# A change to a kernel

A Trainium2 kernel in raw Bass. Each change is traced through the code before it is run; then its result is given, and at the end why.

## The inputs

The reference program's inputs, by name, type and shape:

~~~text
L0_attn_hidden_states: float32 [4, 512, 128]
L0_attn_Wq: float32 [128, 128]
L0_attn_bq: float32 [128]
L0_attn_Wk: float32 [128, 128]
L0_attn_bk: float32 [128]
L0_attn_Wv: float32 [128, 128]
L0_attn_bv: float32 [128]
L0_attn_Wo: float32 [128, 128]
L0_attn_bo: float32 [128]
L0_attn_Weq: float32 [128, 128]
L0_attn_beq: float32 [128]
L0_attn_Wek: float32 [128, 128]
L0_attn_bek: float32 [128]
L0_attn_amp_w: float32 [16, 128]
L0_attn_amp_b: float32 [16]
L0_attn_ph_w: float32 [16, 128]
L0_attn_ph_b: float32 [16]
L0_attn_mix_w: float32 [16, 8, 8]
L0_attn_mix_b: float32 [16, 8]
L0_attn_ln_g: float32 [128]
L0_attn_ln_b: float32 [128]
L0_ffn_kernel: bfloat16 [128, 128]
L0_ffn_input_scale: float32 [1]
L0_ffn_kernel_scale: float32 [1]
L0_ffn_bias: bfloat16 [128]
~~~

## The kernel

This version passes the check below. Parts that the changes do not touch are left out, as marked.

~~~python
import concourse.bass as bass
from concourse import mybir
from contextlib import ExitStack
import math
fp32 = mybir.dt.float32
bf16 = mybir.dt.bfloat16
u32 = mybir.dt.uint32
ALU = mybir.AluOpType
ACT = mybir.ActivationFunctionType
B, S, D, H = 4, 512, 128, 16
HD = D // H
P = 128
NT = S // P
GH = 4
NG = H // GH
CH = 8
R = 2 * HD
TERMS = 6
KR = TERMS * R
MP = 3
SUP, DECAY, ENT, EPS = 0.3, 0.1, 0.5, 1e-5
SCALE = 1.0 / math.sqrt(HD)
NEG = -3.0e38
GROUPS = ((0, 3), (3 * R, 2), (5 * R, 1))
def attention_block(nc, hs, hsT, wqk, bqk, fac_q, fac_k, wv, wv_nat, mixbd, bv_col, mixb, wap, bap,
# ... lines 26 to 28 left out
    with ctx:
        def sb(name, shape, dt=fp32):
            return ctx.enter_context(nc.sbuf_tensor(name, shape, dt))
        def pb(name):
            return ctx.enter_context(nc.psum_tensor(name, [P, 512], fp32))
        def sem(name):
            return ctx.enter_context(nc.semaphore(name))
        hsT_sb = sb("hsT_sb", [P, B * S])
        hs_sb = sb("hs_sb", [P, B * NT, D])
        wqk_sb = sb("wqk_sb", [P, 4, P])
        bqk_sb = sb("bqk_sb", [P, 4])
        fac_sb = [sb("facq_sb", [P, 2, S]), sb("fack_sb", [P, 2, S])]
# ... lines 41 to 43 left out
        wo_sb = sb("wo_sb", [P, D])
        bo_sb = sb("bo_sb", [P, D])
        g_sb = sb("g_sb", [P, D])
        b_sb = sb("b_sb", [P, D])
        kern_sb = sb("kern_sb", [P, D], bf16)
        kq_sb = sb("kq_sb", [P, D], bf16)
        sc_sb = sb("sc_sb", [P, 2])
        rs_sb = sb("rs_sb", [P, 2])
        ss_sb = sb("ss_sb", [P, 1])
        fb_sb = sb("fb_sb", [P, D], bf16)
        id_sb = sb("id_sb", [P, P])
        idb_sb = sb("idb_sb", [P, P], bf16)
        fix_sb = sb("fix_sb", [P, P])
        km_sb = sb("km_sb", [P, 2])
        neghalf = sb("neghalf", [P, NT])
        halfpi = sb("halfpi", [P, 1])
        proj = sb("proj", [P, S])
        faced = sb("faced", [P, 2, S])
        parts = sb("parts", [P, 3, 2, S], bf16)
        Qst = sb("Qst", [P, NG, 2, GH, S], bf16)
        Kst = sb("Kst", [P, NG, 2, GH, S], bf16)
        Kd = sb("Kd", [P, 2, 2, S], bf16)
        fixed_all = sb("fixed", [P, NT * (S + P)])
        R_all = sb("R_sb", [P, 2, NT * (S + P)])
# ... lines 68 to 72 left out
        PT = sb("PT", [P, 2, GH, S])
        V = sb("V", [P, B * NT, H, HD])
        Vst = sb("Vst", [P, 2, NT, GH, 32])
        CT = sb("CT", [P, NG, S])
# ... lines 77 to 79 left out
        scored = [by_tile(R_all[:, i, :]) for i in range(2)]
        scored_diag = [on_diagonal(R_all[:, i, :]) for i in range(2)]
        mpart = lambda i: mparts[:, i * GH * NT:(i + 1) * GH * NT]
        early = PT[:, :, :, :].rearrange("p a b c -> p (a b c)")
        at = [0]
        def lent(n):
            at[0] += n
            return early[:, at[0] - n:at[0]]
# ... lines 88 to 92 left out
        VS = Rm[:, :, :, :, :].rearrange("p a b c d -> p (a b c d)").rearrange("p (i n) -> p i n", n=2 * D)
# ... lines 94 to 107 left out
        SB = [pb(f"SB{i}") for i in range(3)]
        EB = pb("EB")
        ST = [pb("ST0"), pb("ST1")]
        CB = pb("CB")
        MB = pb("MB")
        VP = [CB, SB[2]]
        MBh = MB[:, :].bitcast(bf16)
        in_first = sem("in_first")
        in_rest = sem("in_rest")
        const_set = sem("const_set")
        proj_ready = sem("proj_ready")
        proj_copied = sem("proj_copied")
        faced_ready = sem("faced_ready")
        hi_ready = sem("hi_ready")
        left_ready = sem("left_ready")
        mid_ready = sem("mid_ready")
        parts_ready = sem("parts_ready")
        parts_stored = sem("parts_stored")
        stacks_in = [sem(f"stacks_in{i}") for i in range(NG)]
# ... lines 127 to 150 left out
        k_dve = sem("k_dve")
        out_done = sem("out_done")
        passed = sem("passed")
        PE_C, DVE_C, POOL_C, ACT_C = 8, 59, 9, 2
        LAG = 6
        MAXIMA_AT = (0, 2)
        CONTEXT_AT = [(3, 0), (3, 2), (4, 0), (5, 3)]
        NORMED_AT, OUTPUT_AT, QUANTIZED_AT, FFN_AT = (6, 2), (7, 1), (13, 3), (14, 1)
        def hold(eng, s, value):
            if isinstance(value, int):
                if value > 0:
                    eng.wait_ge(s, value)
            else:
                eng.wait_ge(s, value)
        def hold_apart(eng, s, value):
            hold(eng, s, value)
            if not isinstance(value, int):
                eng.sem_inc(passed, 1)
        block = ctx.enter_context(nc.Block())
        NFIRST, NREST = 6, 19
        @block.sync
        def _(sp):
            def take(s, dst, src):
                sp.dma_start(dst, src).then_inc(s, 16)
            sp.sem_inc(out_done, 16)
            take(in_first, wqk_sb[:, :, :], wqk)
            take(in_first, hsT_sb[:, :], hsT)
            take(in_first, bqk_sb[:, :], bqk)
            take(in_first, fac_sb[0][:, :, :], fac_q)
            take(in_first, fac_sb[1][:, :, :], fac_k)
            take(in_first, id_sb[:, :], ident)
            take(in_rest, wap_sb[:, :], wap)
            take(in_rest, wvn_sb[:, :], wv_nat)
            take(in_rest, mix_sb[:, :], mixbd)
            take(in_rest, wv_sb[:, 0:D], wv)
            take(in_rest, bvc_sb[:, :], bv_col)
            take(in_rest, bap_sb[:, :], bap.partition_broadcast(P))
            take(in_rest, bvv_sb[:, 0:D], bv_row.partition_broadcast(P))
            take(in_rest, bvv_sb[:, D:2 * D], mixb.partition_broadcast(P))
            take(in_rest, fix_sb[:, :], diagfix)
            take(in_rest, km_sb[:, :], kmask)
            take(in_rest, hs_sb[:, :, :], hs.rearrange("(i p) d -> p i d", p=P))
            take(in_rest, wo_sb[:, :], wo)
            take(in_rest, bo_sb[:, :], bo.partition_broadcast(P))
            take(in_rest, g_sb[:, :], ln_g.partition_broadcast(P))
            take(in_rest, b_sb[:, :], ln_b.partition_broadcast(P))
            take(in_rest, kern_sb[:, :], kern)
            take(in_rest, fb_sb[:, :], fbias.partition_broadcast(P))
            take(in_rest, sc_sb[:, 0:1], s_in.partition_broadcast(P))
            take(in_rest, sc_sb[:, 1:2], s_k.partition_broadcast(P))
            def store_parts(b, k):
                hold_apart(sp, parts_ready, 4 * b + (k + 1))
                dst = scratch[b, k % 2, k // 2].rearrange("p f r h n -> (r h) (p f) n")
                sp.dma_start(dst, parts[:, :, :, :].rearrange("p a f n -> p (a f) n")).then_inc(parts_stored, 16)
            def load_stacks(b, c):
                bb, g = (b, c) if c < NG else (b + 1, c - NG)
                hold_apart(sp, st_ready, 64 * b + 16 * (c - 3))
                hold_apart(sp, parts_stored, 64 * bb + (32 * (g // 2) + 32))
                for side, st_ in ((0, Qst), (1, Kst)):
                    for f in range(2):
                        src = scratch[bb, side, g // 2, :, f, :, 4 * (g % 2):4 * (g % 2) + 4, :]\
                            .rearrange("p r h n -> r p (h n)")
                        for row, n in GROUPS:
                            part = 3 - n
                            if side == 0:
                                from_ = src[:, part:part + 1, :].broadcast_to([R, n, GH * S])
                            else:
                                from_ = src[:, 0:n, :]
                            sp.dma_start(st_[row:row + n * R, g, f, :, :].rearrange("p j n -> p (j n)"), from_)\
                                .then_inc(stacks_in[g], 16)
            for k in range(4):
                store_parts(0, k)
                if k == 1:
                    load_stacks(0, 0)
                    load_stacks(0, 1)
            load_stacks(0, 2)
            def write_out(b):
                hold_apart(sp, c_dve, DVE_C * b + DVE_C)
                sp.dma_start(out[b].rearrange("(t p) d -> p t d", p=P), x1[:, :, :]).then_inc(out_done, 16)
            def body(b, first=False, last=False):
                for c in range(NG):
                    if not last:
                        store_parts(b + 1, c)
                    if not last or c == 0:
                        load_stacks(b, c + 3)
                if not first:
                    write_out(b - 1)
# ... lines 238 to 241 left out
            write_out(B - 1)
            sp.wait_ge(out_done, 16 * B + 16)
        @block.tensor
        def _(pe):
            mm = nc.tensor.matmul
            def project(b, k, wait_sem, wait_value):
                hold(pe, wait_sem, wait_value)
                mm(MB[:, :], wqk_sb[:, k, :], hsT_sb[:, bass.ds(b * S, S)] if not isinstance(b, int)
                   else hsT_sb[:, b * S:b * S + S], start=True, stop=True).then_inc(proj_ready, 1)
            def entangled(b, c, j):
                g = c % NG
                if j == 0:
                    hold(pe, stacks_in[g], (12 * 16) * b + (12 * 16) * (1 + c // NG))
                hold(pe, kd_ready, 32 * b + (8 * c + 2 * j + 2))
                hold(pe, fixed_ready, 16 * b + (4 * c + j))
                for t in range(NT):
                    tile = slice(t * P, t * P + P)
                    e = mm(EB[:, tile], Qst[0:KR, g, 0, j, tile], Kd[0:KR, j % 2, 1, tile], start=True, stop=True)
                e.then_inc(e_ready, 1)
            def scores(b, c, j, t):
                g = c % NG
                tile = slice(t * P, t * P + P)
                i = 4 * j + t
                hold(pe, r_ready, 64 * b + (16 * c + (i - 2 if i else 0)))
                bank = SB[i % 3]
                s = mm(bank[:, tile], Qst[0:KR, g, 0, j, tile], Kd[0:KR, j % 2, 0, tile], start=True, stop=True)
                if t > 0:
                    s = mm(bank[:, 0:t * P], Qst[0:KR, g, 0, j, tile], Kst[0:KR, g, 0, j, 0:t * P],
                           start=True, stop=True)
                if t < NT - 1:
                    s = mm(bank[:, (t + 1) * P:S], Qst[0:KR, g, 1, j, tile],
                           Kst[0:KR, g, 1, j, (t + 1) * P:S], start=True, stop=True)
                s.then_inc(s_ready, 1)
            KM = KR + MP
            def scores_t(b, c, t, j):
                g = c % NG
                if t == 0 and j == 0:
                    hold(pe, mrows_in, 128 * b + 32 * (c + 1))
                    hold(pe, rm_ready, 16 * b + 4 * (c + 1))
                tile = slice(t * P, t * P + P)
                hold(pe, exp_ready, 64 * b + (16 * c + 4 * t + j - 1))
                bank = ST[j % 2]
# ... lines 284 to 300 left out
            def maxima_t(b, c, first):
                hold(pe, msplit, 16 * b + 4 * (c + 1))
                if first and c == 0:
                    hold(pe, proj_copied, 4)
                if not first and c in (1, 2):
                    hold(pe, c_dve, DVE_C * (b - 1) + (6, 9)[c - 1])
                mm(MBh[:, 0:P], mparts[:, :], idb_sb[:, :],
                   start=True, stop=True, is_transpose=True).then_inc(mt_ready, 1)
            def ending(b, slot, i):
                n = lambda x: PE_C * b + x
                after_dve = lambda x: hold(pe, c_dve, DVE_C * b + x)
                if (slot, i) in CONTEXT_AT:
                    t = CONTEXT_AT.index((slot, i))
                    if t == 0:
                        hold(pe, ct_copied, 4 * b + 4)
                    if t > 0:
                        after_dve(2 * t)
                    for g in range(NG):
                        m = mm(MB[:, g * P:g * P + P], CT[:, g, t * P:t * P + P], id_sb[:, :],
                               start=True, stop=True, is_transpose=True)
                    m.then_inc(c_pe, 1)
                if (slot, i) == NORMED_AT:
                    after_dve(8)
                    for t in range(NT):
                        m = mm(MB[:, t * P:t * P + P], cn[:, t, :], id_sb[:, :], start=True, stop=True, is_transpose=True)
                    m.then_inc(c_pe, 1)
                if (slot, i) == OUTPUT_AT:
                    hold(pe, c_act, ACT_C * b + 1)
                    for t in range(NT):
                        m = mm(MB[:, t * P:t * P + P], cnT[:, t * P:t * P + P], wo_sb[:, :], start=True, stop=True)
                    m.then_inc(c_pe, 1)
                if (slot, i) == QUANTIZED_AT:
                    after_dve(44)
                    for t in range(NT):
                        m = mm(MBh[:, t * P:t * P + P], xq[:, t, :], idb_sb[:, :], start=True, stop=True, is_transpose=True)
                    m.then_inc(c_pe, 1)
                if (slot, i) == (15, 3):
                    after_dve(45)
                if (slot, i) == FFN_AT:
                    hold(pe, c_act, ACT_C * b + 2)
                    for t in range(NT):
                        m = mm(MB[:, t * P:t * P + P], xqT[:, t * P:t * P + P], kq_sb[:, :], start=True, stop=True)
                    m.then_inc(c_pe, 1)
            pe.wait_ge(in_rest, 16 * NREST)
            mm(ST[0][:, 0:D], wvn_sb[:, :], mix_sb[:, :], start=True, stop=True)
            pe.wait_ge(vprep, 1)
            mm(ST[0][:, D:2 * D], bvb_sb[:, :], mix_sb[:, :], start=True, stop=True).then_inc(vp_ready, 1)
            pe.wait_ge(in_first, 16 * NFIRST)
            for k in range(4):
                project(0, k, proj_copied, k)
            for i in range(B * NT):
                m = mm(ST[1][:, i * 2 * H:(i + 1) * 2 * H], hsT_sb[:, i * P:i * P + P], wap_sb[:, :],
                       start=True, stop=True)
            m.then_inc(vp_ready, 1)
            pe.wait_ge(vprep, 3)
            for i in range(B * NT // 2):
                hold(pe, vp_copied, i - 1)
                for h_ in range(2):
                    m = mm(VP[i % 2][:, h_ * 2 * D:(h_ + 1) * 2 * D],
                           hsT_sb[:, (2 * i + h_) * P:(2 * i + h_ + 1) * P], wv_sb[:, :], start=True, stop=True)
                m.then_inc(vp_ready, 1)
            entangled(0, 0, 0)
            for j in range(GH):
                for t in range(NT):
                    scores(0, 0, j, t)
                    if j == 0 and t == 1:
                        hold(pe, vp_copied, B * NT // 2)
                    if t == 3:
                        entangled(0, (j + 1) // GH, (j + 1) % GH)
            pe.wait_ge(vprep, 4)
            def step(b, c, t, first, last):
                for i in range(NT):
                    if not (last and c == NG - 1):
                        scores(b, c + 1, t, i)
                    n_ = 4 * (c + 1) + t + 1
                    if i == 3 and not (last and n_ >= H):
                        entangled(b, n_ // 4, n_ % 4)
                    k = 4 * t + i - LAG
                    if not (first and c == 0 and k < 0):
                        scores_t(b, c - (k < 0), k % 16 // 4, k % 4)
                    if i == 0 and not (first and c == 0 and t < 3):
                        contexts(b, c - (t < 3), (t - 3) % NT)
                    if (t, i) == MAXIMA_AT:
                        maxima_t(b, c, first)
                    if (t, i) == (1, 0) and not last:
                        project(b + 1, c, mt_copied, 4 * b + (c + 1))
                    if (t, i) == (1, 3) and not last:
                        hold(pe, proj_copied, 4 * b + (c + 5))
                    if not first:
                        ending(b - 1, 4 * c + t, i)
            def body(b, first=False, last=False):
                for c in range(NG):
                    for t in range(NT):
                        step(b, c, t, first, last)
# ... lines 395 to 406 left out
                    ending(B - 1, slot, i)
        @block.scalar
        def _(act):
            def copy_proj(b, k):
                hold(act, proj_ready, 4 * b + (k + 1))
                hold(act, faced_ready, 4 * b + k)
                nc.scalar.activation(proj[:, :], MB[:, :], ACT.Identity, bias=bqk_sb[:, k:k + 1])\
                    .then_inc(proj_copied, 1)
            def cast_hi(b, k):
                hold(act, faced_ready, 4 * b + (k + 1))
                hold(act, parts_stored, 64 * b + 16 * k)
                nc.scalar.activation(parts[:, 0, :, :], faced[:, :, :], ACT.Copy).then_inc(hi_ready, 1)
            def cast_mid(b, k):
                hold(act, left_ready, 4 * b + (k + 1))
                nc.scalar.activation(parts[:, 1, :, :], faced[:, :, :], ACT.Copy).then_inc(mid_ready, 1)
            def place_maxima(b, c):
                hold(act, mt_copied, 4 * b + (c + 1))
                for f in range(2):
                    act.dma_start(Qst[KR:KR + MP, c, f, :, :].rearrange("p j n -> p (j n)"), mrows[:, :])\
                        .then_inc(mrows_in, 16)
# ... lines 427 to 436 left out
            def ending(b, slot):
                if slot == 7:
                    hold(act, c_pe, PE_C * b + 5)
                    nc.scalar.activation(cnT[:, :], MB[:, :], ACT.Copy).then_inc(c_act, 1)
                if slot == 14:
                    hold(act, c_pe, PE_C * b + 7)
                    nc.scalar.activation(xqT[:, :], MBh[:, 0:S], ACT.Copy).then_inc(c_act, 1)
            act.wait_ge(in_first, 16 * NFIRST)
            for k in range(4):
                copy_proj(0, k)
                cast_hi(0, k)
                cast_mid(0, k)
            act.wait_ge(vprep, 4)
            co = lambda i: co_sb[:, i, :].rearrange("p (i h) -> p i h", h=H)
            nc.scalar.activation(co(0), ap_sb[:, :, 0:H], ACT.Exp, scale=-1.0).then_inc(vact, 1)
            nc.scalar.activation(co(1), ap_sb[:, :, H:2 * H], ACT.Tanh).then_inc(vact, 1)
            act.wait_ge(vact, 2)
            nc.scalar.activation(co_sb[:, 2, :], co_sb[:, 1, :], ACT.Sin, scale=math.pi).then_inc(vact, 1)
            act.wait_ge(const_set, 2)
            act.wait_ge(vprep, 5)
            nc.scalar.activation(co_sb[:, 3, :], co_sb[:, 3, :], ACT.Sin, scale=-math.pi, bias=halfpi[:, :])\
                .then_inc(vact, 1)
            def body(b, first=False, last=False):
                for c in range(NG):
                    for t in range(NT):
                        if not first:
                            ending(b - 1, 4 * c + t)
                        for j in range(GH):
                            k = 4 * t + j - LAG
                            if not (first and c == 0 and k < 0):
                                exps(b, c - (k < 0), k % 16 // 4, k % 4)
                            if (t, j) == (2, 1) and not (first and c == 0):
                                copy_contexts(b, c - 1)
                            if (t, j) == (0, 2):
                                place_maxima(b, c)
                            if not last and (t, j) == (1, 0):
                                copy_proj(b + 1, c)
                            if not last and (t, j) == (2, 0):
                                cast_hi(b + 1, c)
                            if not last and (t, j) == (3, 0):
                                cast_mid(b + 1, c)
# ... lines 478 to 487 left out
        def _(pool):
            pool.memset(neghalf[:, :], -0.5).then_inc(const_set, 1)
            pool.memset(halfpi[:, :], math.pi / 2).then_inc(const_set, 1)
            pool.memset(Vst[:, :, :, :, :], 0.0).then_inc(const_set, 1)
            pool.wait_ge(const_set, 3)
            pool.memset(Vst[:, :, :, :, HD:HD + 1], 1.0).then_inc(const_set, 1)
            pool.wait_ge(const_set, 4)
            pool.memset(Kst[KR:KR + MP, :, :, :, :], 1.0).then_inc(const_set, 1)
            pool.wait_ge(in_first, 16 * NFIRST)
            pool.wait_ge(const_set, 5)
            def split(b, k, step):
              if step == 0:
                hold(pool, proj_copied, 4 * b + (k + 1))
                hold(pool, parts_ready, 4 * b + k)
                both = proj[:, :].unsqueeze(1).broadcast_to([P, 2, S])
                nc.gpsimd.tensor_tensor(faced[:, :, :], both, fac_sb[k % 2][:, :, :], ALU.mult)\
                    .then_inc(faced_ready, 1)
              if step == 1:
                hold(pool, hi_ready, 4 * b + (k + 1))
                nc.gpsimd.tensor_tensor(faced[:, :, :], faced[:, :, :], parts[:, 0, :, :], ALU.subtract)\
                    .then_inc(left_ready, 1)
              if step == 2:
                hold(pool, mid_ready, 4 * b + (k + 1))
                nc.gpsimd.tensor_tensor(parts[:, 2, :, :], faced[:, :, :], parts[:, 1, :, :], ALU.subtract)\
                    .then_inc(parts_ready, 1)
            def less_maxima(b, c, j):
                g = c % NG
                hold(pool, r_ready, 16 * (4 * b) + (16 * c + 4 * j + 4))
                hold(pool, st_ready, 16 * (4 * b) + 16 * (c - 1))
                m = mx[:, g % 2, NT * j:NT * j + NT].unsqueeze(2).broadcast_to([P, NT, P])
                nc.gpsimd.tensor_tensor(Rm[:, g % 2, j, :, :], scored_diag[j % 2], m, ALU.subtract).then_inc(rm_ready, 1)
# ... lines 519 to 525 left out
            def ending(b, slot):
                def reciprocal_root(before, n):
                    hold_apart(pool, c_dve, DVE_C * b + before)
                    pool.tensor_scalar(ve[:, :], mv[:, :, 1], EPS, None, ALU.add).then_inc(c_pool, 1)
                    hold(pool, c_pool, POOL_C * b + n)
                    nc.gpsimd.tensor_tensor(rstd[:, :], ve[:, :], neghalf[:, :], ALU.pow).then_inc(c_pool, 1)
                rows = lambda x: x[:, :].unsqueeze(1).broadcast_to([P, NT, D])
                if slot == 8:
                    reciprocal_root(18, 1)
                if slot == 10:
                    hold(pool, c_dve, DVE_C * b + 22)
                    nc.gpsimd.tensor_tensor(x1[:, :, :], x1[:, :, :], rows(g_sb), ALU.mult).then_inc(c_pool, 1)
                    hold(pool, c_pool, POOL_C * b + 3)
                    nc.gpsimd.tensor_tensor(x1[:, :, :], x1[:, :, :], rows(b_sb), ALU.add).then_inc(c_pool, 1)
                    hold_apart(pool, c_pool, POOL_C * b + 4)
                    h_ = hs_sb[:, b * NT:b * NT + NT, :] if isinstance(b, int) else hs_sb[:, bass.ds(b * NT, NT), :]
                    nc.gpsimd.tensor_tensor(x1[:, :, :], x1[:, :, :], h_, ALU.add).then_inc(c_pool, 1)
                if slot == 11:
                    reciprocal_root(30, 6)
                if slot == 15:
                    reciprocal_root(55, 8)
            for k in range(4):
                for step in range(3):
                    split(0, k, step)
            pool.wait_ge(v_mixed, 1)
            for j in range(GH):
                less_maxima(0, 0, j)
            def body(b, first=False, last=False):
                for c in range(NG):
                    for j in range(GH):
                        if not first:
                            ending(b - 1, 4 * c + j)
                        if j == 0:
                            place_values(b, c)
                            if not last:
                                split(b + 1, c, 0)
                        if not (last and c == NG - 1):
                            less_maxima(b, c + 1, j)
                        if j in (1, 2) and not last:
                            split(b + 1, c, j)
# ... lines 566 to 572 left out
        def _(dve):
            v = nc.vector
            bc = lambda x, n=NT: x[:, :].unsqueeze(1).broadcast_to([P, n, D])
            v.memset(fixed_all[:, :], 0.0).then_inc(k_dve, 1)
            v.memset(mparts[:, :], 0.0).then_inc(k_dve, 1)
            dve.wait_ge(in_rest, 16 * NREST)
            dve.wait_ge(in_first, 16 * NFIRST)
            v.tensor_copy(idb_sb[:, :], id_sb[:, :]).then_inc(k_dve, 1)
            v.tensor_copy(bvb_sb[:, :], bvc_sb[:, 0:1].broadcast_to([P, P])).then_inc(vprep, 1)
            dve.wait_ge(vp_ready, 1)
            v.tensor_copy(wv_sb[:, D:2 * D], ST[0][:, 0:D]).then_inc(vprep, 1)
            v.tensor_tensor(bvv_sb[:, D:2 * D], bvv_sb[:, D:2 * D], ST[0][:, D:2 * D], ALU.add).then_inc(vprep, 1)
            dve.wait_ge(vp_ready, 2)
            v.tensor_tensor(ap_sb[:, :, :], ST[1][:, :].rearrange("p (i n) -> p i n", n=2 * H),
# ... lines 587 to 594 left out
            def link(ins):
                chain[0] += 1
                ins.then_inc(vprep, 1)
                dve.wait_ge(vprep, chain[0])
# ... lines 599 to 607 left out
            NI = B * NT
# ... lines 609 to 612 left out
            link(v.tensor_tensor(val, val, V[:, :, :, :], ALU.add))
            v.tensor_tensor(V[:, :, :, 1:HD], sup[:, :, :, 0:HD - 1], fac(2, HD - 1), ALU.mult).then_inc(vprep, 1)
            chain[0] += 1
            link(v.tensor_tensor(V[:, :, :, 0:1], sup[:, :, :, HD - 1:HD], fac(2, 1), ALU.mult))
            v.tensor_tensor(V[:, :, :, :], val, V[:, :, :, :], ALU.add).then_inc(v_mixed, 1)
            kk = [3]
            def klink(ins):
                kk[0] += 1
                ins.then_inc(k_dve, 1)
                dve.wait_ge(k_dve, kk[0])
            klink(v.reciprocal(rs_sb[:, :], sc_sb[:, :]))
            klink(v.tensor_tensor(ss_sb[:, :], sc_sb[:, 0:1], sc_sb[:, 1:2], ALU.mult))
            def quantize(dst, src, a, t1, t2, scale, step, part=(0, 9), n=None, base=0, settle=None):
                if n is not None and part[0] > 0:
                    n[0] = base + part[0]
                    settle()
                bits = lambda x: x.bitcast(u32)
                for k in range(*part):
                    if k == 0:
                        step(v.tensor_scalar(a, src, scale, None, ALU.mult))
                    if k == 1:
                        step(v.tensor_scalar(bits(t1), bits(a), 0x7F800000, None, ALU.bitwise_and))
                    if k == 2:
                        step(v.tensor_scalar(t1, t1, 2.0 ** -6, 1.5 * 2.0 ** 20, ALU.max, ALU.mult))
                    if k == 3:
                        step(v.tensor_tensor(a, a, t1, ALU.add))
                    if k == 4:
                        step(v.tensor_tensor(a, a, t1, ALU.subtract))
                    if k == 5:
                        step(v.tensor_tensor(t1, a, a, ALU.mult))
                    if k == 6:
                        step(v.tensor_scalar(t1, t1, 448.0 ** 2, 3e38, ALU.is_gt, ALU.mult))
                    if k == 7:
                        step(v.tensor_scalar(t1, t1, 3e38, 0.0, ALU.mult, ALU.mult))
                    if k == 8:
                        step(v.tensor_tensor(dst, a, t1, ALU.add))
            QUANTIZE_AT = ((0, 2), (2, 5), (5, 7), (7, 9))
            quantize(kq_sb[:, :], kern_sb[:, :], q1[:, 0, :], q2[:, 0, :], None, rs_sb[:, 1:2], klink)
            NK = kk[0]
            def k_stacks(b, c, j):
                g = c % NG
                if j == 0:
                    hold(dve, stacks_in[g], (12 * 16) * b + (12 * 16) * (1 + c // NG))
                hold(dve, s_ready, 64 * b + (16 * c + 4 * j - 4))
                for s in range(2):
                    v.tensor_scalar(Kd[0:KR, j % 2, s, :], Kst[0:KR, g, 0, j, :], km_sb[0:KR, s:s + 1], None, ALU.mult)\
                        .then_inc(kd_ready, 1)
# ... lines 660 to 694 left out
                def step(ins, chained=True):
                    n[0] += 1
                    ins.then_inc(c_dve, 1)
                    if chained:
                        settle()
                def settle():
                    hold_apart(dve, c_dve, done(n[0]))
# ... lines 702 to 778 left out
            def body(b, first=False, last=False):
                for c in range(NG):
                    more = not (last and c == NG - 1)
                    for j in range(GH):
                        n_ = 4 * (c + 1) + j + 1
                        if more:
                            fix_diagonal(b, c + 1, j)
                        for t in range(NT):
                            if more:
                                complete(b, c + 1, j, t)
                            if j == 0 and t == 1:
                                copy_maxima(b, c)
                            if t == 1 and not (last and n_ >= H):
                                k_stacks(b, n_ // 4, n_ % 4)
                            if not first:
                                ending(b - 1, 4 * c + j, t)
                    if more:
                        split_maxima(b, c + 1)
# ... lines 797 to 803 left out
def _constants(np):
# ... lines 805 to 811 left out
    diagfix = np.where(q >= k, 1.0, np.exp(-2 * DECAY * (k - q)))
    kmask = np.zeros((P, 2))
    for row, n in GROUPS:
        for i in range(n * R):
            kmask[row + i, i // n // HD] = 1
    return {"fac_q": fac_q, "fac_k": fac_k, "ident": np.eye(P), "diagfix": diagfix, "kmask": kmask}
def kernel(**inputs):
    import numpy as np
    import concourse.bacc as _bacc
    from concourse.bass_utils import run_bass_kernel_spmd as _run
    a = {n.removeprefix("L0_"): np.asarray(x) for n, x in inputs.items()}
    w = {n.removeprefix("attn_"): x for n, x in a.items()}
    f32 = np.float32
    tokens = w["hidden_states"].reshape(B * S, D)
    def chunked(x, kind):
        return x.reshape(H // CH, CH, HD, *x.shape[1:]).swapaxes(1, 2)
    def rows(plain, entangled):
        x = np.concatenate([chunked(plain, 0), chunked(entangled, 1)], axis=1)
        return x.reshape(H // CH, P, *x.shape[3:])
    wq, wk = rows(w["Wq"], w["Weq"]), rows(w["Wk"], w["Wek"])
    bq, bk = rows(w["bq"], w["beq"]), rows(w["bk"], w["bek"])
    mixbd = np.zeros((H, HD, H, HD), f32)
    for h in range(H):
        mixbd[h, :, h, :] = w["mix_w"][h].T
    arrays = {
        "hs": tokens, "hsT": tokens.T,
        "wqk": np.stack([wq[0], wk[0], wq[1], wk[1]]).transpose(2, 0, 1),
        "bqk": np.stack([bq[0], bk[0], bq[1], bk[1]]).T,
        "wv": w["Wv"].T, "wv_nat": w["Wv"], "mixbd": mixbd.reshape(D, D), "bv_col": w["bv"].reshape(D, 1),
        "mixb": w["mix_b"].reshape(D), "wap": np.concatenate([w["amp_w"], w["ph_w"]]).T,
        "bap": np.concatenate([w["amp_b"], w["ph_b"]]), "bv_row": w["bv"], "wo": w["Wo"].T, "bo": w["bo"],
        "ln_g": w["ln_g"], "ln_b": w["ln_b"], "kern": w["ffn_kernel"], "s_in": w["ffn_input_scale"],
        "s_k": w["ffn_kernel_scale"], "fbias": w["ffn_bias"],
    }
    arrays.update({n: x.astype(f32) for n, x in _constants(np).items()})
    arrays = {f"in_{n}": np.ascontiguousarray(x) for n, x in arrays.items()}
    nc = _bacc.Bacc("TRN2", target_bir_lowering=False, num_devices=1)
    args = {n.removeprefix("in_"): nc.dram_tensor(n, x.shape, mybir.dt.from_np(x.dtype), kind="ExternalInput").ap()
            for n, x in arrays.items()}
    scratch = nc.dram_tensor("stacks", (B, 2, H // CH, 3, 2, R, CH, S), bf16, kind="Internal").ap()
    out = nc.dram_tensor("out", (B, S, D), fp32, kind="ExternalOutput").ap()
    attention_block(nc, scratch=scratch, out=out, **args)
    r = _run(nc, [arrays], core_ids=[0])
    return r.results[0]["out"]
~~~

## The check

Each version is built for the chip and then run in the instruction-level simulator with its race detector on. The run must end, and the outputs must be finite and agree with the reference within bounds. A version can fail by a data race, a semaphore race, a deadlock, NaN or inf, wrong values, a read of memory that it has not written, or a refusal by the build. The simulator fills memory that was never written with NaN and refuses most reads of bytes that still belong to an earlier tile.

## Change 1, to the kernel above

~~~diff
--- before.py
+++ after.py
@@ -59,7 +59,7 @@
         halfpi = sb("halfpi", [P, 1])
         proj = sb("proj", [P, S])
         faced = sb("faced", [P, 2, S])
-        parts = sb("parts", [P, 3, 2, S], bf16)
+        parts = sb("parts", [P, 2, 3, S], bf16)
         Qst = sb("Qst", [P, NG, 2, GH, S], bf16)
         Kst = sb("Kst", [P, NG, 2, GH, S], bf16)
         Kd = sb("Kd", [P, 2, 2, S], bf16)
@@ -80,6 +80,10 @@
         scored = [by_tile(R_all[:, i, :]) for i in range(2)]
         scored_diag = [on_diagonal(R_all[:, i, :]) for i in range(2)]
         mpart = lambda i: mparts[:, i * GH * NT:(i + 1) * GH * NT]
+        R_flat = R_all[:, :, :].rearrange("p a b -> p (a b)")
+        faced_early = R_flat[:, 0:2 * S].rearrange("p (f n) -> p f n", f=2)
+        parts_early = [R_flat[:, (2 + 3 * i) * S:(5 + 3 * i) * S].bitcast(bf16).rearrange("p (f a n) -> p f a n", f=2, a=3)
+                       for i in range(2)]
         early = PT[:, :, :, :].rearrange("p a b c -> p (a b c)")
         at = [0]
         def lent(n):
@@ -114,6 +118,11 @@
         MBh = MB[:, :].bitcast(bf16)
         in_first = sem("in_first")
         in_rest = sem("in_rest")
+        in_late = sem("in_late")
+        ones_set = sem("ones_set")
+        early_ready = sem("early_ready")
+        early_split = sem("early_split")
+        early_stored = sem("early_stored")
         const_set = sem("const_set")
         proj_ready = sem("proj_ready")
         proj_copied = sem("proj_copied")
@@ -156,6 +165,8 @@
         MAXIMA_AT = (0, 2)
         CONTEXT_AT = [(3, 0), (3, 2), (4, 0), (5, 3)]
         NORMED_AT, OUTPUT_AT, QUANTIZED_AT, FFN_AT = (6, 2), (7, 1), (13, 3), (14, 1)
+        def piece(b, k):
+            return 4 * b + (k - 1)
         def hold(eng, s, value):
             if isinstance(value, int):
                 if value > 0:
@@ -167,19 +178,20 @@
             if not isinstance(value, int):
                 eng.sem_inc(passed, 1)
         block = ctx.enter_context(nc.Block())
-        NFIRST, NREST = 6, 19
+        NFIRST, NREST, NLATE = 5, 10, 12
+        LOADS = 8
         @block.sync
         def _(sp):
             def take(s, dst, src):
                 sp.dma_start(dst, src).then_inc(s, 16)
             sp.sem_inc(out_done, 16)
             take(in_first, wqk_sb[:, :, :], wqk)
-            take(in_first, hsT_sb[:, :], hsT)
+            take(in_first, hsT_sb[:, 0:S], hsT[:, 0:S])
             take(in_first, bqk_sb[:, :], bqk)
             take(in_first, fac_sb[0][:, :, :], fac_q)
             take(in_first, fac_sb[1][:, :, :], fac_k)
-            take(in_first, id_sb[:, :], ident)
             take(in_rest, wap_sb[:, :], wap)
+            take(in_rest, hsT_sb[:, S:B * S], hsT[:, S:B * S])
             take(in_rest, wvn_sb[:, :], wv_nat)
             take(in_rest, mix_sb[:, :], mixbd)
             take(in_rest, wv_sb[:, 0:D], wv)
@@ -187,42 +199,54 @@
             take(in_rest, bap_sb[:, :], bap.partition_broadcast(P))
             take(in_rest, bvv_sb[:, 0:D], bv_row.partition_broadcast(P))
             take(in_rest, bvv_sb[:, D:2 * D], mixb.partition_broadcast(P))
-            take(in_rest, fix_sb[:, :], diagfix)
             take(in_rest, km_sb[:, :], kmask)
-            take(in_rest, hs_sb[:, :, :], hs.rearrange("(i p) d -> p i d", p=P))
-            take(in_rest, wo_sb[:, :], wo)
-            take(in_rest, bo_sb[:, :], bo.partition_broadcast(P))
-            take(in_rest, g_sb[:, :], ln_g.partition_broadcast(P))
-            take(in_rest, b_sb[:, :], ln_b.partition_broadcast(P))
-            take(in_rest, kern_sb[:, :], kern)
-            take(in_rest, fb_sb[:, :], fbias.partition_broadcast(P))
-            take(in_rest, sc_sb[:, 0:1], s_in.partition_broadcast(P))
-            take(in_rest, sc_sb[:, 1:2], s_k.partition_broadcast(P))
+            def take_late():
+                take(in_late, fix_sb[:, :], diagfix)
+                take(in_late, id_sb[:, :], ident)
+                take(in_late, kern_sb[:, :], kern)
+                take(in_late, sc_sb[:, 0:1], s_in.partition_broadcast(P))
+                take(in_late, sc_sb[:, 1:2], s_k.partition_broadcast(P))
+                for h_ in range(2):
+                    take(in_late, hs_sb[:, h_ * 8:h_ * 8 + 8, :], hs.rearrange("(i p) d -> p i d", p=P)[:, h_ * 8:h_ * 8 + 8, :])
+                take(in_late, wo_sb[:, :], wo)
+                take(in_late, bo_sb[:, :], bo.partition_broadcast(P))
+                take(in_late, g_sb[:, :], ln_g.partition_broadcast(P))
+                take(in_late, b_sb[:, :], ln_b.partition_broadcast(P))
+                take(in_late, fb_sb[:, :], fbias.partition_broadcast(P))
+            def store(what, b, k, s):
+                sp.dma_start(scratch[b, k % 2, k // 2].rearrange("f p r h n -> (r h) (f p) n"),
+                             what.rearrange("p f a n -> p (f a) n")).then_inc(s, 16)
             def store_parts(b, k):
-                hold_apart(sp, parts_ready, 4 * b + (k + 1))
-                dst = scratch[b, k % 2, k // 2].rearrange("p f r h n -> (r h) (p f) n")
-                sp.dma_start(dst, parts[:, :, :, :].rearrange("p a f n -> p (a f) n")).then_inc(parts_stored, 16)
+                hold_apart(sp, parts_ready, piece(b, k))
+                store(parts[:, :, :, :], b, k, parts_stored)
             def load_stacks(b, c):
                 bb, g = (b, c) if c < NG else (b + 1, c - NG)
                 hold_apart(sp, st_ready, 64 * b + 16 * (c - 3))
-                hold_apart(sp, parts_stored, 64 * bb + (32 * (g // 2) + 32))
-                for side, st_ in ((0, Qst), (1, Kst)):
-                    for f in range(2):
-                        src = scratch[bb, side, g // 2, :, f, :, 4 * (g % 2):4 * (g % 2) + 4, :]\
-                            .rearrange("p r h n -> r p (h n)")
-                        for row, n in GROUPS:
-                            part = 3 - n
-                            if side == 0:
-                                from_ = src[:, part:part + 1, :].broadcast_to([R, n, GH * S])
-                            else:
-                                from_ = src[:, 0:n, :]
-                            sp.dma_start(st_[row:row + n * R, g, f, :, :].rearrange("p j n -> p (j n)"), from_)\
-                                .then_inc(stacks_in[g], 16)
-            for k in range(4):
-                store_parts(0, k)
-                if k == 1:
-                    load_stacks(0, 0)
-                    load_stacks(0, 1)
+                if isinstance(bb, int) and bb == 0 and g < 2:
+                    sp.wait_ge(early_stored, 32)
+                else:
+                    hold_apart(sp, parts_stored, 64 * bb + 32 * (g // 2))
+                for row, n in GROUPS:
+                    part = 3 - n
+                    stack = lambda st_: st_[row:row + n * R, g, :, :, :].rearrange("p f j n -> p f (j n)")
+                    from_ = lambda side, p0, p1: scratch[bb, side, g // 2, :, p0:p1, :, 4 * (g % 2):4 * (g % 2) + 4, :]\
+                        .rearrange("f p r h n -> (p r) f (h n)")
+                    sp.dma_start(stack(Kst), from_(1, 0, n)).then_inc(stacks_in[g], 16)
+                    for f in range(2) if n > 1 else ():
+                        one = scratch[bb, 0, g // 2, f, part, :, 4 * (g % 2):4 * (g % 2) + 4, :]\
+                            .rearrange("r h n -> r (h n)").unsqueeze(0).broadcast_to([n, R, GH * S])
+                        sp.dma_start(Qst[row:row + n * R, g, f, :, :].rearrange("p j n -> p (j n)"), one)\
+                            .then_inc(stacks_in[g], 16)
+                    if n == 1:
+                        sp.dma_start(stack(Qst), from_(0, part, part + 1)).then_inc(stacks_in[g], 16)
+            for k in range(2):
+                sp.wait_ge(early_split, 5 * k + 5)
+                store(parts_early[k], 0, k, early_stored)
+            load_stacks(0, 0)
+            load_stacks(0, 1)
+            take_late()
+            store_parts(0, 2)
+            store_parts(0, 3)
             load_stacks(0, 2)
             def write_out(b):
                 hold_apart(sp, c_dve, DVE_C * b + DVE_C)
@@ -244,14 +268,14 @@
         @block.tensor
         def _(pe):
             mm = nc.tensor.matmul
-            def project(b, k, wait_sem, wait_value):
+            def project(b, k, wait_sem, wait_value, bank=MB, done=proj_ready):
                 hold(pe, wait_sem, wait_value)
-                mm(MB[:, :], wqk_sb[:, k, :], hsT_sb[:, bass.ds(b * S, S)] if not isinstance(b, int)
-                   else hsT_sb[:, b * S:b * S + S], start=True, stop=True).then_inc(proj_ready, 1)
+                mm(bank[:, :], wqk_sb[:, k, :], hsT_sb[:, bass.ds(b * S, S)] if not isinstance(b, int)
+                   else hsT_sb[:, b * S:b * S + S], start=True, stop=True).then_inc(done, 1)
             def entangled(b, c, j):
                 g = c % NG
                 if j == 0:
-                    hold(pe, stacks_in[g], (12 * 16) * b + (12 * 16) * (1 + c // NG))
+                    hold(pe, stacks_in[g], (LOADS * 16) * b + (LOADS * 16) * (1 + c // NG))
                 hold(pe, kd_ready, 32 * b + (8 * c + 2 * j + 2))
                 hold(pe, fixed_ready, 16 * b + (4 * c + j))
                 for t in range(NT):
@@ -277,6 +301,8 @@
                 g = c % NG
                 if t == 0 and j == 0:
                     hold(pe, mrows_in, 128 * b + 32 * (c + 1))
+                    if isinstance(b, int) and b == c == 0:
+                        pe.wait_ge(ones_set, NG)
                     hold(pe, rm_ready, 16 * b + 4 * (c + 1))
                 tile = slice(t * P, t * P + P)
                 hold(pe, exp_ready, 64 * b + (16 * c + 4 * t + j - 1))
@@ -301,7 +327,7 @@
             def maxima_t(b, c, first):
                 hold(pe, msplit, 16 * b + 4 * (c + 1))
                 if first and c == 0:
-                    hold(pe, proj_copied, 4)
+                    hold(pe, early_split, 1)
                 if not first and c in (1, 2):
                     hold(pe, c_dve, DVE_C * (b - 1) + (6, 9)[c - 1])
                 mm(MBh[:, 0:P], mparts[:, :], idb_sb[:, :],
@@ -341,13 +367,13 @@
                     for t in range(NT):
                         m = mm(MB[:, t * P:t * P + P], xqT[:, t * P:t * P + P], kq_sb[:, :], start=True, stop=True)
                     m.then_inc(c_pe, 1)
+            pe.wait_ge(in_first, 16 * NFIRST)
+            for k in range(4):
+                project(0, k, None, 0, (MB, EB, SB[0], SB[1])[k], early_ready if k < 2 else proj_ready)
             pe.wait_ge(in_rest, 16 * NREST)
             mm(ST[0][:, 0:D], wvn_sb[:, :], mix_sb[:, :], start=True, stop=True)
             pe.wait_ge(vprep, 1)
             mm(ST[0][:, D:2 * D], bvb_sb[:, :], mix_sb[:, :], start=True, stop=True).then_inc(vp_ready, 1)
-            pe.wait_ge(in_first, 16 * NFIRST)
-            for k in range(4):
-                project(0, k, proj_copied, k)
             for i in range(B * NT):
                 m = mm(ST[1][:, i * 2 * H:(i + 1) * 2 * H], hsT_sb[:, i * P:i * P + P], wap_sb[:, :],
                        start=True, stop=True)
@@ -359,7 +385,9 @@
                     m = mm(VP[i % 2][:, h_ * 2 * D:(h_ + 1) * 2 * D],
                            hsT_sb[:, (2 * i + h_) * P:(2 * i + h_ + 1) * P], wv_sb[:, :], start=True, stop=True)
                 m.then_inc(vp_ready, 1)
+            pe.wait_ge(early_split, 6)
             entangled(0, 0, 0)
+            pe.wait_ge(proj_copied, 2)
             for j in range(GH):
                 for t in range(NT):
                     scores(0, 0, j, t)
@@ -368,6 +396,7 @@
                     if t == 3:
                         entangled(0, (j + 1) // GH, (j + 1) % GH)
             pe.wait_ge(vprep, 4)
+            pe.wait_ge(in_late, 16 * NLATE)
             def step(b, c, t, first, last):
                 for i in range(NT):
                     if not (last and c == NG - 1):
@@ -385,7 +414,7 @@
                     if (t, i) == (1, 0) and not last:
                         project(b + 1, c, mt_copied, 4 * b + (c + 1))
                     if (t, i) == (1, 3) and not last:
-                        hold(pe, proj_copied, 4 * b + (c + 5))
+                        hold(pe, proj_copied, piece(b + 1, c))
                     if not first:
                         ending(b - 1, 4 * c + t, i)
             def body(b, first=False, last=False):
@@ -407,18 +436,18 @@
                     ending(B - 1, slot, i)
         @block.scalar
         def _(act):
-            def copy_proj(b, k):
-                hold(act, proj_ready, 4 * b + (k + 1))
-                hold(act, faced_ready, 4 * b + k)
-                nc.scalar.activation(proj[:, :], MB[:, :], ACT.Identity, bias=bqk_sb[:, k:k + 1])\
+            def copy_proj(b, k, bank=MB):
+                hold(act, proj_ready, piece(b, k))
+                hold(act, faced_ready, piece(b, k) - 1)
+                nc.scalar.activation(proj[:, :], bank[:, :], ACT.Identity, bias=bqk_sb[:, k:k + 1])\
                     .then_inc(proj_copied, 1)
             def cast_hi(b, k):
-                hold(act, faced_ready, 4 * b + (k + 1))
-                hold(act, parts_stored, 64 * b + 16 * k)
-                nc.scalar.activation(parts[:, 0, :, :], faced[:, :, :], ACT.Copy).then_inc(hi_ready, 1)
+                hold(act, faced_ready, piece(b, k))
+                hold(act, parts_stored, 64 * b + 16 * (k - 2))
+                nc.scalar.activation(parts[:, :, 0, :], faced[:, :, :], ACT.Copy).then_inc(hi_ready, 1)
             def cast_mid(b, k):
-                hold(act, left_ready, 4 * b + (k + 1))
-                nc.scalar.activation(parts[:, 1, :, :], faced[:, :, :], ACT.Copy).then_inc(mid_ready, 1)
+                hold(act, left_ready, piece(b, k))
+                nc.scalar.activation(parts[:, :, 1, :], faced[:, :, :], ACT.Copy).then_inc(mid_ready, 1)
             def place_maxima(b, c):
                 hold(act, mt_copied, 4 * b + (c + 1))
                 for f in range(2):
@@ -442,10 +471,10 @@
                     hold(act, c_pe, PE_C * b + 7)
                     nc.scalar.activation(xqT[:, :], MBh[:, 0:S], ACT.Copy).then_inc(c_act, 1)
             act.wait_ge(in_first, 16 * NFIRST)
-            for k in range(4):
-                copy_proj(0, k)
-                cast_hi(0, k)
-                cast_mid(0, k)
+            copy_proj(0, 2, SB[0])
+            cast_hi(0, 2)
+            copy_proj(0, 3, SB[1])
+            cast_mid(0, 2)
             act.wait_ge(vprep, 4)
             co = lambda i: co_sb[:, i, :].rearrange("p (i h) -> p i h", h=H)
             nc.scalar.activation(co(0), ap_sb[:, :, 0:H], ACT.Exp, scale=-1.0).then_inc(vact, 1)
@@ -456,6 +485,8 @@
             act.wait_ge(vprep, 5)
             nc.scalar.activation(co_sb[:, 3, :], co_sb[:, 3, :], ACT.Sin, scale=-math.pi, bias=halfpi[:, :])\
                 .then_inc(vact, 1)
+            cast_hi(0, 3)
+            cast_mid(0, 3)
             def body(b, first=False, last=False):
                 for c in range(NG):
                     for t in range(NT):
@@ -492,23 +523,23 @@
             pool.wait_ge(const_set, 3)
             pool.memset(Vst[:, :, :, :, HD:HD + 1], 1.0).then_inc(const_set, 1)
             pool.wait_ge(const_set, 4)
-            pool.memset(Kst[KR:KR + MP, :, :, :, :], 1.0).then_inc(const_set, 1)
+            pool.memset(Kst[KR:KR + MP, 0, :, :, :], 1.0).then_inc(ones_set, 1)
             pool.wait_ge(in_first, 16 * NFIRST)
-            pool.wait_ge(const_set, 5)
+            pool.wait_ge(ones_set, 1)
             def split(b, k, step):
               if step == 0:
-                hold(pool, proj_copied, 4 * b + (k + 1))
-                hold(pool, parts_ready, 4 * b + k)
+                hold(pool, proj_copied, piece(b, k))
+                hold(pool, parts_ready, piece(b, k) - 1)
                 both = proj[:, :].unsqueeze(1).broadcast_to([P, 2, S])
                 nc.gpsimd.tensor_tensor(faced[:, :, :], both, fac_sb[k % 2][:, :, :], ALU.mult)\
                     .then_inc(faced_ready, 1)
               if step == 1:
-                hold(pool, hi_ready, 4 * b + (k + 1))
-                nc.gpsimd.tensor_tensor(faced[:, :, :], faced[:, :, :], parts[:, 0, :, :], ALU.subtract)\
+                hold(pool, hi_ready, piece(b, k))
+                nc.gpsimd.tensor_tensor(faced[:, :, :], faced[:, :, :], parts[:, :, 0, :], ALU.subtract)\
                     .then_inc(left_ready, 1)
               if step == 2:
-                hold(pool, mid_ready, 4 * b + (k + 1))
-                nc.gpsimd.tensor_tensor(parts[:, 2, :, :], faced[:, :, :], parts[:, 1, :, :], ALU.subtract)\
+                hold(pool, mid_ready, piece(b, k))
+                nc.gpsimd.tensor_tensor(parts[:, :, 2, :], faced[:, :, :], parts[:, :, 1, :], ALU.subtract)\
                     .then_inc(parts_ready, 1)
             def less_maxima(b, c, j):
                 g = c % NG
@@ -544,7 +575,7 @@
                     reciprocal_root(30, 6)
                 if slot == 15:
                     reciprocal_root(55, 8)
-            for k in range(4):
+            for k in (2, 3):
                 for step in range(3):
                     split(0, k, step)
             pool.wait_ge(v_mixed, 1)
@@ -575,9 +606,25 @@
             bc = lambda x, n=NT: x[:, :].unsqueeze(1).broadcast_to([P, n, D])
             v.memset(fixed_all[:, :], 0.0).then_inc(k_dve, 1)
             v.memset(mparts[:, :], 0.0).then_inc(k_dve, 1)
+            for g in range(1, NG):
+                v.memset(Kst[KR:KR + MP, g, :, :, :], 1.0).then_inc(ones_set, 1)
+            dve.wait_ge(in_first, 16 * NFIRST)
+            n_early = [0]
+            def early(ins):
+                n_early[0] += 1
+                ins.then_inc(early_split, 1)
+                dve.wait_ge(early_split, n_early[0])
+            for k, bank in ((0, MB), (1, EB)):
+                dve.wait_ge(early_ready, k + 1)
+                early(v.scalar_tensor_tensor(out=faced_early, in0=bank[:, :].unsqueeze(1).broadcast_to([P, 2, S]),
+                                             scalar=bqk_sb[:, k:k + 1], in1=fac_sb[k][:, :, :],
+                                             op0=ALU.add, op1=ALU.mult))
+                part = lambda i: parts_early[k][:, :, i, :]
+                early(v.tensor_copy(part(0), faced_early))
+                early(v.tensor_tensor(faced_early, faced_early, part(0), ALU.subtract))
+                early(v.tensor_copy(part(1), faced_early))
+                early(v.tensor_tensor(part(2), faced_early, part(1), ALU.subtract))
             dve.wait_ge(in_rest, 16 * NREST)
-            dve.wait_ge(in_first, 16 * NFIRST)
-            v.tensor_copy(idb_sb[:, :], id_sb[:, :]).then_inc(k_dve, 1)
             v.tensor_copy(bvb_sb[:, :], bvc_sb[:, 0:1].broadcast_to([P, P])).then_inc(vprep, 1)
             dve.wait_ge(vp_ready, 1)
             v.tensor_copy(wv_sb[:, D:2 * D], ST[0][:, 0:D]).then_inc(vprep, 1)
@@ -615,11 +662,13 @@
             chain[0] += 1
             link(v.tensor_tensor(V[:, :, :, 0:1], sup[:, :, :, HD - 1:HD], fac(2, 1), ALU.mult))
             v.tensor_tensor(V[:, :, :, :], val, V[:, :, :, :], ALU.add).then_inc(v_mixed, 1)
-            kk = [3]
+            dve.wait_ge(in_late, 16 * NLATE)
+            kk = [2]
             def klink(ins):
                 kk[0] += 1
                 ins.then_inc(k_dve, 1)
                 dve.wait_ge(k_dve, kk[0])
+            klink(v.tensor_copy(idb_sb[:, :], id_sb[:, :]))
             klink(v.reciprocal(rs_sb[:, :], sc_sb[:, :]))
             klink(v.tensor_tensor(ss_sb[:, :], sc_sb[:, 0:1], sc_sb[:, 1:2], ALU.mult))
             def quantize(dst, src, a, t1, t2, scale, step, part=(0, 9), n=None, base=0, settle=None):
@@ -652,7 +701,7 @@
             def k_stacks(b, c, j):
                 g = c % NG
                 if j == 0:
-                    hold(dve, stacks_in[g], (12 * 16) * b + (12 * 16) * (1 + c // NG))
+                    hold(dve, stacks_in[g], (LOADS * 16) * b + (LOADS * 16) * (1 + c // NG))
                 hold(dve, s_ready, 64 * b + (16 * c + 4 * j - 4))
                 for s in range(2):
                     v.tensor_scalar(Kd[0:KR, j % 2, s, :], Kst[0:KR, g, 0, j, :], km_sb[0:KR, s:s + 1], None, ALU.mult)\
@@ -813,7 +862,7 @@
     kmask = np.zeros((P, 2))
     for row, n in GROUPS:
         for i in range(n * R):
-            kmask[row + i, i // n // HD] = 1
+            kmask[row + i, i % R // HD] = 1
     return {"fac_q": fac_q, "fac_k": fac_k, "ident": np.eye(P), "diagfix": diagfix, "kmask": kmask}
 def kernel(**inputs):
     import numpy as np
@@ -848,7 +897,7 @@
     nc = _bacc.Bacc("TRN2", target_bir_lowering=False, num_devices=1)
     args = {n.removeprefix("in_"): nc.dram_tensor(n, x.shape, mybir.dt.from_np(x.dtype), kind="ExternalInput").ap()
             for n, x in arrays.items()}
-    scratch = nc.dram_tensor("stacks", (B, 2, H // CH, 3, 2, R, CH, S), bf16, kind="Internal").ap()
+    scratch = nc.dram_tensor("stacks", (B, 2, H // CH, 2, 3, R, CH, S), bf16, kind="Internal").ap()
     out = nc.dram_tensor("out", (B, S, D), fp32, kind="ExternalOutput").ap()
     attention_block(nc, scratch=scratch, out=out, **args)
     r = _run(nc, [arrays], core_ids=[0])
~~~

### Trace

1. The hunks, in order.
   - `parts` becomes [P, 2, 3, S] (f before part).
   - `faced_early` and `parts_early` are views over `R_all`.
   - New semaphores: `in_late`, `ones_set`, `early_ready`, `early_split`, `early_stored`.
   - `piece(b, k)` is added; the load groups become 5, 10 and 12; `LOADS = 8`.
   - SP: split loads, `store`, reshaped `load_stacks`, a new prologue.
   - PE: the first projections go to MB, EB, SB[0], SB[1]; waits move; `ones_set` and `in_late` waits are added.
   - ACT: prologue for k = 2, 3 only, with `cast_hi(0, 3)` later.
   - Pool: ones memset for g = 0 only, on `ones_set`; `piece` counts.
   - DVE: ones memsets for g = 1..3, the early split of pieces 0 and 1, `idb_sb` moved.
   - `kmask` index and scratch shape (f before part).

2. Load counts. `in_first`: wqk, hsT part, bqk, two fac = 5. `in_rest`: wap, hsT rest, wvn, mix, wv, bvc, bap, two bvv, km = 10. `in_late`: fix, id, kern, two sc, two hs, wo, bo, g, b, fb = 12. All equal the constants, and each wait is for the full total.

3. Do the stacks still hold matching rows? R = 16, so the groups are rows 0–47, 48–79 and 80–95. K is laid out by `"f p r h n -> (p r) f (h n)"`, row = p·16 + r. Q uses `.unsqueeze(0).broadcast_to([n, R, GH * S])`, row = copy·16 + r. `kmask` uses `i % R // HD`, the same order. p has stride R·CH·S and r has CH·S, so (p r) merges. DMAs per load: K 3, Q 2 + 2 + 1, total 8 = LOADS. The store writes `(f p)` into scratch with the f-first shape, matching `parts`. Consistent.

4. `piece` counts. (0,2) gives 1, (0,3) gives 2, (1,0) gives 3. `cast_hi` waits `parts_stored` 0, 16, 32 for those. `load_stacks(0, 2)` waits 32, the two stores; the load for bb = 1, g = 0 waits 64, four stores; for g = 2 it waits 96, six. `early_stored` 32 is both early stores in full. The SP waits 5 and 10 on `early_split` match five DVE steps per piece. Correct.

5. Does the early view fit, and is it free? `R_all` has 2·4·640 = 5120 fp32 per partition. `faced_early` takes 0–1023, piece 0 takes 1024–2559, piece 1 takes 2560–4095; 1536 fp32 make 3072 bf16 = 2·3·512. `complete`, which presumably rewrites `R_all`, is left out. What is visible: `early_stored` 32 precedes `load_stacks` on SP, then `stacks_in` precedes `k_stacks`, `kd_ready` and the scores. Any writer that consumes scores is therefore ordered after the early stores.

6. PSUM. Projections 0–3 use four different banks. MB is read by early step 1, and `maxima_t` waits `early_split` 1. EB is read by step 6, and `entangled(0,0,0)` follows `pe.wait_ge(early_split, 6)`. SB[0] and SB[1] are read by ACT, and the scores follow `pe.wait_ge(proj_copied, 2)`. SB[2] keeps the `vp_copied` wait. The new `scalar_tensor_tensor` has one PSUM tensor input, one SBUF tensor and a [P, 1] scalar; the Trainium skill's PSUM page allows VectorE one tensor input from PSUM. Each early step is followed by a wait for its own completion, which the VectorE page's warning on same-engine read-after-write calls for.

7. Could the prologue stall? ACT's `copy_proj(0, 3)` needs `faced_ready` 1, from Pool's split(0,2,0), which needs only `proj_copied` 1. Split(0,2,2) needs `mid_ready` 1, and ACT issues `cast_mid(0, 2)` before it waits on `vprep` 4. `cast_hi(0, 3)` needs `parts_stored` 16, whose store sits behind `take_late()`; the SP items before it need only `early_split` 10 and `early_stored` 32. DVE's `in_late` wait does not depend on ACT's later casts. No printed cycle.

8. Moved reads. `id_sb` is read by DVE after its `in_late` wait and by PE's later transposes after `pe.wait_ge(in_late, ...)`. `idb_sb` is written by the first `klink`; `maxima_t` waits `msplit`, raised later by DVE. Count: kk runs 2, then 3 for idb, 4 and 5, then nine quantize steps, 14, the old NK. Waits in left-out lines on `const_set` 5 or `k_dve` 3 cannot be checked and are not assumed. `early` in the DVE block is a local function; `lent` keeps the outer name.

9. The ones rows. Before, Pool wrote all of `Kst[KR:KR + MP]` with `const_set`, which in the printed lines Pool alone raised, and waited for 5. Now Pool has:
   `pool.memset(Kst[KR:KR + MP, 0, :, :, :], 1.0).then_inc(ones_set, 1)`
   `pool.wait_ge(ones_set, 1)`
   and DVE has:
   `for g in range(1, NG):` `v.memset(Kst[KR:KR + MP, g, :, :, :], 1.0).then_inc(ones_set, 1)`.
   The memory is disjoint: g = 0 against g = 1..3, rows 96–98, while the stack DMAs fill rows 0–95. PE's `pe.wait_ge(ones_set, NG)` needs 1 + 3 = 4, every increment, so it is sound.

10. Which increment meets Pool's wait for 1? Is Pool's memset ordered with DVE's? Pool reaches it after `const_set` 4, through its own four memsets. DVE reaches its three after two memsets of its own, with no printed wait on Pool; Pool has no wait on DVE before it either. The engines are independent processors. Four increments therefore come from two unordered engines, and a threshold of 1 may be reached by Pool's increment or by the first DVE one. On a schedule where DVE is earlier, Pool passes with its g = 0 memset unfinished. Pool's next work touches `faced`, not those rows, yet the wait does not identify its increment. That is a wait different increments can meet.

11. Does anything close it? `pool.wait_ge(in_first, 16 * NFIRST)` lies between the memset and the wait but orders only DMAs. DVE's memsets precede its own `in_first` wait, so they are not held by it. Other new semaphores compare well: `early_split` is raised by DVE alone, `early_ready` by PE alone, and the DMA totals are waited in full. Only this partial count has two producers.

12. Weighing. Layout, counts, banks and buffer reuse hold in the printed lines. The open fault is the Pool wait on `ones_set` 1, built into the ordering rather than depending on values and met in the prologue. The forecast is a semaphore race; what remains for a pass is that the detector may tolerate a wait protecting no memory.

Verdict before the run: it fails with a semaphore race (chance of passing: 14 in 100).

### Result

The version failed with a semaphore race.

~~~text
SemaphoreRace: Pool (I-3660) waits for semaphore $103 ones_set >= 1, which can be met by DVE (I-4075) (incremented it to 1) and also by Pool (I-3657) (incremented it to 4): on hardware the wait may pass after either.
~~~

## Trying a fix

Steps 10 and 11 found this fault. Pool (I-3660) is `pool.wait_ge(ones_set, 1)`; DVE (I-4075) raises the semaphore to 1, and Pool (I-3657), its g = 0 memset, may bring it last, to 4. Pool needs a count that DVE never raises.

~~~diff
--- before.py
+++ after.py
@@ -303,5 +303,5 @@
                     hold(pe, mrows_in, 128 * b + 32 * (c + 1))
                     if isinstance(b, int) and b == c == 0:
-                        pe.wait_ge(ones_set, NG)
+                        pe.wait_ge(ones_set, NG - 1)
                     hold(pe, rm_ready, 16 * b + 4 * (c + 1))
                 tile = slice(t * P, t * P + P)
@@ -524,7 +524,7 @@
             pool.memset(Vst[:, :, :, :, HD:HD + 1], 1.0).then_inc(const_set, 1)
             pool.wait_ge(const_set, 4)
-            pool.memset(Kst[KR:KR + MP, 0, :, :, :], 1.0).then_inc(ones_set, 1)
+            pool.memset(Kst[KR:KR + MP, 0, :, :, :], 1.0).then_inc(const_set, 1)
             pool.wait_ge(in_first, 16 * NFIRST)
-            pool.wait_ge(ones_set, 1)
+            pool.wait_ge(const_set, 5)
             def split(b, k, step):
               if step == 0:
~~~

`const_set` again gets five increments from Pool, and `ones_set` only DVE's three, which PE awaits in full. The g = 0 rows reach PE through Pool's wait for 5 and the later `rm_ready`, as before the change. The counts balance and no wait closes a cycle. The remaining risk is a second fault behind the first, most likely a left-out line that uses `R_all` or a late load too soon. A pass is more likely than not. Chance of passing: 73 in 100.

The patched version passed the check.

The pass confirms that the patch cures the race and that the simulator finds no other fault in the patched version, which was not run on a chip. The DVE memsets and their freedom from Pool's order remain, so nothing of the change is given up. The cause says "Pool needs a count that DVE never raises"; a wait for all `NG` = 4 increments of `ones_set` would also name Pool's memset, but would hold Pool for DVE.

## Why change 1 failed

Where every increment is 1 and the waiting engine knows none of them to have landed, as here, a wait for a count may leave out an increment only if that increment is ordered after the wait, or after the increments that it counts. The message applies this rule: the wait may pass after either engine's increment. Before the change Pool raised `const_set` five times and waited for 5, the full total in the printed lines, so its wait left none of them out.

On a chip no printed line would read those `Kst` rows too soon. Pool's next printed work touches `proj`, `faced`, `parts`, not those `Kst` rows, and PE's reader waited for all 4 increments. Left-out lines also wait on these semaphores perhaps, and the chip was not run.

The trace in hindsight. The trace's verdict was right, and step 10 decided it. Step 9's total of 4 for PE holds, as does step 11's remark that the `in_first` wait orders only DMAs. Recounted: loads 5, 10 and 12, `LOADS` 8, view end 4096 of 5120, `NK` 14. Step 5 rested on the left-out `complete`; step 8 left waits in unprinted lines open. The patched version keeps the layout, the bank use and the early views, so its pass settles those doubts in the simulator, except step 8's doubt over a left-out wait for `const_set` 5: the patched version raises `const_set` to 5 again, so its pass says nothing of such a wait in the failing one. The doubt in step 12, whether the detector tolerates this wait because it protects no memory, is settled: it does not.

To carry over. When part of a job moves to another engine and both engines increment one semaphore by 1, check every wait on it for less than the full total: unless the increments are ordered, a partial count does not say which engine has finished.
